# Slot schedule of the work-bank uses in the attention phase, and the load queue's waits around the early q1 stack

A Trainium2 kernel in raw Bass, reviewed for correctness before it was run.

## The reference

~~~python
import numpy as np
import jax
import jax.numpy as jnp
def _softmax(x, axis=-1):
    return jax.nn.softmax(x, axis=axis)
def _gelu(x):
    return jax.nn.gelu(x, approximate=True)
def _silu(x):
    return jax.nn.silu(x)
def _sigmoid(x):
    return jax.nn.sigmoid(x)
def _layernorm(x, axis=-1, eps=1e-05):
    m = jnp.mean(x, axis=axis, keepdims=True)
    v = jnp.var(x, axis=axis, keepdims=True)
    return (x - m) / jnp.sqrt(v + eps)
def _scatter_add(tgt, idx, src, axis=0):
    return tgt.at[idx].add(src)
def _segment_sum(src, seg, n):
    return jax.ops.segment_sum(src, seg, n)
kernel_name = 'mk_cond_seq_d2_seqx_r2_caf0f7'
def setup_inputs(seed: int=0):
    np.random.seed(seed)
    _w = jnp.asarray
    def _rec_inputs():
        import jax
        import jax.numpy as jnp
        _rk = jax.random.key(seed)
        x = 7.22e-05 + 1 * jax.random.normal(jax.random.fold_in(_rk, 1), (16, 512, 512), jnp.float32)
        _lenS = 512 - jax.random.randint(jax.random.fold_in(_rk, 7), (16,), 0, max(1, 512 // 4) + 1, jnp.int32)
        _lenS2 = 512 - jax.random.randint(jax.random.fold_in(_rk, 8), (16,), 0, max(1, 512 // 4) + 1, jnp.int32)
        cond_2048 = 0.00386106 + 1.00199 * jax.random.normal(jax.random.fold_in(_rk, 11), (16, 1024), jnp.float32)
        _validS = jnp.arange(512)[None, :] < _lenS[:, None]
        _validS2 = jnp.arange(512)[None, :] < _lenS2[:, None]
        _causal = jnp.tril(jnp.ones((512, 512), dtype=bool))
        mask_BxS_ff1 = jnp.where(jnp.ones((16, 512), dtype=bool), 1.0, 0.0).astype(jnp.float32)
        mask_BxSx1_fk1 = jnp.where(jnp.ones((16, 512, 1), dtype=bool), 1.0, 0.0).astype(jnp.float32)
        return (x, cond_2048, mask_BxS_ff1, mask_BxSx1_fk1)
    x, cond_2048, mask_BxS_ff1, mask_BxSx1_fk1 = _rec_inputs()
    def _L0_cond_setup():
        import jax, jax.numpy as jnp
        import numpy as np
        B, T, D, H, TE = (8, 512, 512, 16, 1024)
        LN_EPS = 1e-05
        def layer_norm(x, w, b):
            m = jnp.mean(x, axis=-1, keepdims=True)
            v = jnp.var(x, axis=-1, keepdims=True)
            return (x - m) / jnp.sqrt(v + LN_EPS) * w + b
        key = jax.random.key(seed)
        ks = jax.random.split(key, 8)
        s = lambda k, sh: jax.random.normal(k, sh, jnp.float32) * 0.02
        return dict(x=jax.random.normal(ks[0], (B, T, D), jnp.float32), emb=jax.random.normal(ks[1], (B, TE), jnp.float32), src_mask=jnp.ones((B, T), jnp.float32), norm_w=jnp.ones((D,), jnp.float32), norm_b=jnp.zeros((D,), jnp.float32), q_w=s(ks[2], (D, D)), q_b=jnp.zeros((D,), jnp.float32), k_w=s(ks[3], (D, D)), k_b=jnp.zeros((D,), jnp.float32), v_w=s(ks[4], (D, D)), v_b=jnp.zeros((D,), jnp.float32), emb_w=s(ks[5], (TE, 2 * D)), emb_b=jnp.zeros((2 * D,), jnp.float32), sb_norm_w=jnp.ones((D,), jnp.float32), sb_norm_b=jnp.zeros((D,), jnp.float32), out_w=s(ks[6], (D, D)), out_b=jnp.zeros((D,), jnp.float32))
    _L0_cond_all = _L0_cond_setup()
    _L0_cond_in = {k: v for k, v in _L0_cond_all.items() if k in ('norm_w', 'norm_b', 'q_w', 'q_b', 'k_w', 'k_b', 'v_w', 'v_b', 'emb_w', 'emb_b', 'sb_norm_w', 'sb_norm_b', 'out_w', 'out_b')}
    del _L0_cond_all
    def _L1_cond_setup():
        import jax, jax.numpy as jnp
        import numpy as np
        B, T, D, H, TE = (4, 1024, 512, 8, 1024)
        EPS = 1e-05
        def _ln(x, w, b):
            m = jnp.mean(x, axis=-1, keepdims=True)
            v = jnp.mean((x - m) ** 2, axis=-1, keepdims=True)
            return (x - m) * jax.lax.rsqrt(v + EPS) * w + b
        key = jax.random.key(seed)
        ks = jax.random.split(key, 16)
        s = 0.02
        inp = {'x': jax.random.normal(ks[0], (B, T, D), jnp.float32), 'emb': jax.random.normal(ks[1], (B, TE), jnp.float32), 'src_mask': (jax.random.uniform(ks[2], (B, T, 1)) > 0.2).astype(jnp.float32), 'num_head': H, 'ln_w': jnp.ones((D,), jnp.float32), 'ln_b': jnp.zeros((D,), jnp.float32), 'Wq': jax.random.normal(ks[3], (D, D), jnp.float32) * s, 'bq': jnp.zeros((D,), jnp.float32), 'Wk': jax.random.normal(ks[4], (D, D), jnp.float32) * s, 'bk': jnp.zeros((D,), jnp.float32), 'Wv': jax.random.normal(ks[5], (D, D), jnp.float32) * s, 'bv': jnp.zeros((D,), jnp.float32), 'W_emb': jax.random.normal(ks[6], (TE, 2 * D), jnp.float32) * s, 'b_emb': jnp.zeros((2 * D,), jnp.float32), 'ln2_w': jnp.ones((D,), jnp.float32), 'ln2_b': jnp.zeros((D,), jnp.float32), 'W_out': jax.random.normal(ks[7], (D, D), jnp.float32) * s, 'b_out': jnp.zeros((D,), jnp.float32)}
        return inp
    _L1_cond_all = _L1_cond_setup()
    _L1_cond_in = {k: v for k, v in _L1_cond_all.items() if k in ('ln_w', 'ln_b', 'Wq', 'bq', 'Wk', 'bk', 'Wv', 'bv', 'W_emb', 'b_emb', 'ln2_w', 'ln2_b', 'W_out', 'b_out')}
    del _L1_cond_all
    return {'x': x, 'cond_2048': cond_2048, 'mask_BxS_ff1': mask_BxS_ff1, 'mask_BxSx1_fk1': mask_BxSx1_fk1, 'L0_cond_norm_w': _L0_cond_in['norm_w'], 'L0_cond_norm_b': _L0_cond_in['norm_b'], 'L0_cond_q_w': _L0_cond_in['q_w'], 'L0_cond_q_b': _L0_cond_in['q_b'], 'L0_cond_k_w': _L0_cond_in['k_w'], 'L0_cond_k_b': _L0_cond_in['k_b'], 'L0_cond_v_w': _L0_cond_in['v_w'], 'L0_cond_v_b': _L0_cond_in['v_b'], 'L0_cond_emb_w': _L0_cond_in['emb_w'], 'L0_cond_emb_b': _L0_cond_in['emb_b'], 'L0_cond_sb_norm_w': _L0_cond_in['sb_norm_w'], 'L0_cond_sb_norm_b': _L0_cond_in['sb_norm_b'], 'L0_cond_out_w': _L0_cond_in['out_w'], 'L0_cond_out_b': _L0_cond_in['out_b'], 'L1_cond_ln_w': _L1_cond_in['ln_w'], 'L1_cond_ln_b': _L1_cond_in['ln_b'], 'L1_cond_Wq': _L1_cond_in['Wq'], 'L1_cond_bq': _L1_cond_in['bq'], 'L1_cond_Wk': _L1_cond_in['Wk'], 'L1_cond_bk': _L1_cond_in['bk'], 'L1_cond_Wv': _L1_cond_in['Wv'], 'L1_cond_bv': _L1_cond_in['bv'], 'L1_cond_W_emb': _L1_cond_in['W_emb'], 'L1_cond_b_emb': _L1_cond_in['b_emb'], 'L1_cond_ln2_w': _L1_cond_in['ln2_w'], 'L1_cond_ln2_b': _L1_cond_in['ln2_b'], 'L1_cond_W_out': _L1_cond_in['W_out'], 'L1_cond_b_out': _L1_cond_in['b_out']}
def reference(x, cond_2048, mask_BxS_ff1, mask_BxSx1_fk1, L0_cond_norm_w, L0_cond_norm_b, L0_cond_q_w, L0_cond_q_b, L0_cond_k_w, L0_cond_k_b, L0_cond_v_w, L0_cond_v_b, L0_cond_emb_w, L0_cond_emb_b, L0_cond_sb_norm_w, L0_cond_sb_norm_b, L0_cond_out_w, L0_cond_out_b, L1_cond_ln_w, L1_cond_ln_b, L1_cond_Wq, L1_cond_bq, L1_cond_Wk, L1_cond_bk, L1_cond_Wv, L1_cond_bv, L1_cond_W_emb, L1_cond_b_emb, L1_cond_ln2_w, L1_cond_ln2_b, L1_cond_W_out, L1_cond_b_out):
    import jax
    import jax.numpy as jnp
    def _L0_cond_ref(x, emb, src_mask, norm_w, norm_b, q_w, q_b, k_w, k_b, v_w, v_b, emb_w, emb_b, sb_norm_w, sb_norm_b, out_w, out_b):
        import jax, jax.numpy as jnp
        import numpy as np
        B, T, D, H, TE = (8, 512, 512, 16, 1024)
        LN_EPS = 1e-05
        def layer_norm(x, w, b):
            m = jnp.mean(x, axis=-1, keepdims=True)
            v = jnp.var(x, axis=-1, keepdims=True)
            return (x - m) / jnp.sqrt(v + LN_EPS) * w + b
        Bx, Tx, Dx = x.shape
        xn = layer_norm(x, norm_w, norm_b)
        q = (xn @ q_w + q_b).reshape(Bx, Tx, H, -1)
        k = (xn @ k_w + k_b).reshape(Bx, Tx, H, -1)
        att = jnp.einsum('bnhl,bmhl->bnmh', q, k)
        mask = src_mask.reshape(Bx, 1, Tx, 1)
        att = att + (1.0 - mask) * -1000000.0
        att = jax.nn.softmax(att, axis=2)
        v = ((xn @ v_w + v_b) * src_mask[:, :, None]).reshape(Bx, Tx, H, -1)
        y = jnp.einsum('bnmh,bmhl->bnhl', att, v).reshape(Bx, Tx, Dx)
        e = jax.nn.silu(emb) @ emb_w + emb_b
        scale, shift = jnp.split(e[:, None, :], 2, axis=2)
        h = layer_norm(y, sb_norm_w, sb_norm_b) * (1.0 + scale) + shift
        h = jax.nn.silu(h) @ out_w + out_b
        return x + h
    def _L1_cond_ref(x, emb, src_mask, num_head, ln_w, ln_b, Wq, bq, Wk, bk, Wv, bv, W_emb, b_emb, ln2_w, ln2_b, W_out, b_out):
        import jax, jax.numpy as jnp
        import numpy as np
        B, T, D, H, TE = (4, 1024, 512, 8, 1024)
        EPS = 1e-05
        def _ln(x, w, b):
            m = jnp.mean(x, axis=-1, keepdims=True)
            v = jnp.mean((x - m) ** 2, axis=-1, keepdims=True)
            return (x - m) * jax.lax.rsqrt(v + EPS) * w + b
        b, t, d = x.shape
        h = num_head
        dh = d // h
        xn = _ln(x, ln_w, ln_b)
        q = xn @ Wq + bq
        k = xn @ Wk + bk + (1.0 - src_mask) * -1000000.0
        q = jax.nn.softmax(q.reshape(b, t, h, dh), axis=-1)
        k = jax.nn.softmax(k.reshape(b, t, h, dh), axis=1)
        v = ((xn @ Wv + bv) * src_mask).reshape(b, t, h, dh)
        att = jnp.einsum('bnhd,bnhl->bhdl', k, v)
        y = jnp.einsum('bnhd,bhdl->bnhl', q, att).reshape(b, t, d)
        emb_out = (jax.nn.silu(emb) @ W_emb + b_emb)[:, None, :]
        scale, shift = jnp.split(emb_out, 2, axis=2)
        hh = _ln(y, ln2_w, ln2_b) * (1.0 + scale) + shift
        hh = jax.nn.silu(hh) @ W_out + b_out
        return x + hh
    x = _L0_cond_ref(x, cond_2048, mask_BxS_ff1, L0_cond_norm_w, L0_cond_norm_b, L0_cond_q_w, L0_cond_q_b, L0_cond_k_w, L0_cond_k_b, L0_cond_v_w, L0_cond_v_b, L0_cond_emb_w, L0_cond_emb_b, L0_cond_sb_norm_w, L0_cond_sb_norm_b, L0_cond_out_w, L0_cond_out_b)
    x = _L1_cond_ref(x, cond_2048, mask_BxSx1_fk1, 8, L1_cond_ln_w, L1_cond_ln_b, L1_cond_Wq, L1_cond_bq, L1_cond_Wk, L1_cond_bk, L1_cond_Wv, L1_cond_bv, L1_cond_W_emb, L1_cond_b_emb, L1_cond_ln2_w, L1_cond_ln2_b, L1_cond_W_out, L1_cond_b_out)
    return x
_drawn_inputs = setup_inputs
def setup_inputs(seed=0):
    import zlib
    import numpy as np
    out = dict(_drawn_inputs(seed))
    spreads = {'L0_cond_norm_w': (1.0, 0.2),
     'L0_cond_norm_b': (0.0, 0.1),
     'L0_cond_q_b': (0.0, 0.1),
     'L0_cond_k_b': (0.0, 0.8),
     'L0_cond_v_b': (0.0, 0.1),
     'L0_cond_emb_b': (0.0, 0.1),
     'L0_cond_sb_norm_w': (1.0, 0.2),
     'L0_cond_sb_norm_b': (0.0, 0.1),
     'L0_cond_out_b': (0.0, 0.1),
     'L1_cond_ln_w': (1.0, 0.2),
     'L1_cond_ln_b': (0.0, 0.1),
     'L1_cond_bq': (0.0, 0.8),
     'L1_cond_bk': (0.0, 0.8),
     'L1_cond_bv': (0.0, 0.1),
     'L1_cond_b_emb': (0.0, 0.1),
     'L1_cond_ln2_w': (1.0, 0.2),
     'L1_cond_ln2_b': (0.0, 0.299),
     'L1_cond_b_out': (0.0, 0.1)}
    factors = {'L1_cond_Wq': 8.0, 'L1_cond_Wk': 8.0}
    for name, (base, spread) in spreads.items():
        noise = np.random.default_rng([zlib.crc32(name.encode()), seed]).standard_normal(out[name].shape)
        drawn = base * np.exp(spread * noise) if base else spread * noise
        out[name] = jnp.asarray(drawn.astype(out[name].dtype))
    for name, factor in factors.items():
        out[name] = (out[name] * factor).astype(out[name].dtype)
    return out
~~~

## The kernel before

This version failed with a data race:

~~~text
PsumBankConflict: PSUM bank conflict (core 0): DVE READ(work_bank1) and the earlier PE WRITE(work_bank1) both use PSUM bank 7, partitions 0-31, and nothing orders them: the earlier instruction is PE instruction #257 and engine DVE is only synchronized with PE instructions through #254. Two engines may not access one 2048-byte PSUM bank within the same 32-partition quadrant at the same time, reads included and whether or not their bytes overlap (here partitions 0-127 on PE and 0-127 on DVE): the bank is one single-ported RAM per partition and the hardware does not arbitrate. On trn2 the NEFF runs to completion and NRT reports TRAINIUM_NC_ERROR_TYPE_PSUM_COLLISION (NRT_EXEC_COMPLETED_WITH_ERR, code 1004), a colliding read can return corrupted data and a colliding Activation or DVE write is mostly dropped; measured for every pairing of a PE write, an Activation read or write and a DVE read or write in one block, clean across quadrants and across banks. Order the two with a semaphore wait, or put them on different banks. (neuron-cc's scheduler fences such pairs, in a pass concourse does not run; Tile serializes the accesses to each PSUM bank.)
Prior Instruction I-1015 :  PE Matmult out=[dt.float32@work_bank1_set:[[512, 128], [1, 512]]] in=[dt.float32r@wv_lo_set+1536:[[2048, 128], [1, 512]], dt.float32r@xT_hi_set+1792:[[2048, 128], [1, 128]]] start_tensor_calc=False stop_tensor_calc=True tile_size=(128, 128) tile_position=(0, 0)  update:S[work_full]++1
[cut]
~~~

Parts that the change does not touch are left out, as marked.

~~~python
from contextlib import ExitStack
import concourse.bass as bass
from concourse import mybir
F32 = mybir.dt.float32
F32R = mybir.dt.float32r
ALU = mybir.AluOpType
ACT = mybir.ActivationFunctionType
AXX = mybir.AxisListType.X
P = 128
T = 512
D = 512
TT = T // P
KT = D // P
DH0 = 32
HG = P // DH0
NG = KT
SLOTS = TT * HG
LAG = 3
H0 = NG * HG
DH1 = 64
H1 = D // DH1
TE = 1024
CT = TE // P
EPS = 1e-5
BIG = 1000000.0
DMA = 16
ROWS_MAX = 98
ROWS_EXP = 100
B_ROWS = 2 * (TE // P + 2 * KT) + 3 * KT
def by_head(features):
    return features.rearrange("p (j m) -> p m j", j=HG)
def as_by_head(features):
    return features.rearrange("p (m j) -> p m j", j=HG)
def high_of_weight(act, raw, row_scale, hi, hi_done, src=lambda w: w, dst=lambda w: w):
    for kt in range(KT):
        if row_scale is None:
            act.activation(dst(hi[:, kt, :]), src(raw[:, kt, :]), ACT.Copy).then_inc(hi_done, 1)
        else:
            act.activation(dst(hi[:, kt, :]), src(raw[:, kt, :]), ACT.Copy, scale=row_scale[:, kt:kt + 1]
                           ).then_inc(hi_done, 1)
def low_of_weight(dve, raw, row_scale, hi, lo, hi_done, lo_done, src=lambda w: w, dst=lambda w: w):
    for kt in range(KT):
        dve.wait_ge(hi_done, kt + 1)
        high = dst(hi[:, kt, :].bitcast(F32))
        if row_scale is None:
            last = dve.tensor_tensor(dst(lo[:, kt, :]), src(raw[:, kt, :]), high, ALU.subtract)
        else:
            last = dve.scalar_tensor_tensor(out=dst(lo[:, kt, :]), in0=src(raw[:, kt, :]),
                                            scalar=row_scale[:, kt:kt + 1], in1=high,
                                            op0=ALU.mult, op1=ALU.subtract)
    last.then_inc(lo_done, 1)
class Shared:
    def __init__(self, nc, ctx, B):
        def sb(name, shape):
            return ctx.enter_context(nc.sbuf_tensor(name, shape, F32))
        self.ident = sb("ident", [P, P])
        self.film_a = [sb(f"film_a{i}", [P, KT, B]) for i in range(2)]
        self.film_b = [sb(f"film_b{i}", [P, KT, B]) for i in range(2)]
        self.mask1_col = sb("mask1_col", [P, TT, B])
        self.cols = sb("b_cols", [P, B_ROWS])
        self.eb = [self.cols[:, 16 * i:16 * i + 8] for i in range(2)]
        self.n2w = [self.cols[:, 16 * i + 8:16 * i + 12] for i in range(2)]
        self.n2b = [self.cols[:, 16 * i + 12:16 * i + 16] for i in range(2)]
        self.lnw, self.lnb, self.k_b = (self.cols[:, 32 + 4 * i:36 + 4 * i] for i in range(3))
def attention_phase(nc, shared, x, mask, mask1, norm_w, norm_b, q_w, q_b, k_w, k_b, v_w, v_b, cond, films, b_vectors,
                    yT_dram, sums_dram, mb_dram, mb1_dram):
    B = x.shape[0]
    with ExitStack() as ctx:
        def sb(name, shape, dt=F32):
            return ctx.enter_context(nc.sbuf_tensor(name, shape, dt))
        def bank(name):
            return ctx.enter_context(nc.psum_tensor(name, [P, 512], F32))
        def sem(name):
            return ctx.enter_context(nc.semaphore(name))
        w_hi = {n: sb(f"w{n}_hi", [P, KT, D], F32R) for n in "qkv"}
        w_lo = {n: sb(f"w{n}_lo", [P, KT, D], F32R) for n in "qkv"}
        q_stack = sb("q_stack", [P, NG, HG, T], F32R)
        k_stack = sb("k_stack", [P, NG, HG, T], F32R)
        probs = sb("probs", [P, TT, HG, T])
        probs_sum = sb("probs_sum", [P, HG, T])
        xT_hi = sb("xT_hi", [P, KT, T], F32R)
        xT_lo = sb("xT_lo", [P, KT, T], F32R)
        v_sb = sb("v_sb", [P, TT, D])
        x_sb = sb("x_sb", [P, TT, D])
        stage = {n: sb(f"{n}_stage", [P, 2, T], F32R) for n in "qk"}
        y_stage = sb("y_stage", [P, 2, T])
        sums_stage = sb("sums_stage", [P, T])
        negmax = sb("negmax", [P, SLOTS])
        shift = sb("shift", [SLOTS, 2, P], F32R)
        ident = shared.ident
        head_sel = sb("head_sel", [P, NG, DH0])
        small_rows = sb("small_rows", [2 * KT, P])
        small_cols = sb("small_cols", [P, 2 * KT])
        nw, nb = (small_cols[:, KT * i:KT * (i + 1)] for i in range(2))
        bias_cols = sb("bias_cols", [P, 2, NG])
        bias = {n: bias_cols[:, i, :] for i, n in enumerate("qk")}
        v_bias = sb("v_bias", [P, D])
        mask_col = sb("mask_col", [P, TT, B])
        raw_bias = probs_sum[:, 0:2, :]
        full_bias = probs_sum[:, 2:4, :]
        emb = [[part.rearrange("p c n -> p (c n)").rearrange("p (c n) -> p c n", c=2)
                for part in (x_sb[:, :, :], probs[:, 0, :, :], probs[:, 1, :, :], last)]
               for last in (v_sb[:, :, :], probs[:, 2, :, :])]
        cond_rows = v_sb[0:B, 0:2, :].rearrange("p a n -> p (a n)")
        b_rows = v_sb[0:B_ROWS, 2, 0:P]
        ones = y_stage[0:2, 0, :]
        condT = sb("condT", [P, CT, DH0])
        row_sel = sb("row_sel", [P, B])
        film_rows = raw_bias
        film_c = sb("film_c", [P, 2, KT, B])
        w_raw = {n: probs[:, i, :, :] for i, n in enumerate("qkv")}
        mb_full = probs[0:B, 3, 0, :]
        mb1_full = y_stage[0:B, 1, :]
        mask_full = sums_stage[0:B, :]
        mb = probs[0:B, 3, 1:3, :]
        nb_rep = probs[:, 3, 3, :].rearrange("p (k c) -> p k c", k=KT)
        stats = sb("stats", [P, TT, 6])
        mv = sb("mv", [P, TT, 2])
        var_eps = sb("var_eps", [P, TT])
        rstd = sb("rstd", [P, TT])
        minus_half = sb("minus_half", [P, TT])
        max_bank = [bank(f"max_bank{i}") for i in range(2)]
        exp_bank = [bank(f"exp_bank{i}") for i in range(2)]
        y_bank = bank("y_bank")
        sums_bank = bank("sums_bank")
        work_bank = [bank(f"work_bank{i}") for i in range(2)]
        ident_zero, ident_done = sem("ident_zero"), sem("ident_done")
        norm_in, bias_in, mask_in = sem("norm_in"), sem("bias_in"), sem("mask_in")
        cond_in, b_rows_in, emb_in = sem("cond_in"), sem("b_rows_in"), sem("emb_in")
        cond_act, cond_turned, condT_done = sem("cond_act"), sem("cond_turned"), sem("condT_done")
        film_full, film_copied, row_sel_done = sem("film_full"), sem("film_copied"), sem("row_sel_done")
        film_made, film_step = sem("film_made"), sem("film_step")
        ones_set, ones_in, head_sel_zero = sem("ones_set"), sem("ones_in"), sem("head_sel_zero")
        w_in = {n: sem(f"w{n}_in") for n in "qkv"}
        cols_made, cols_done = sem("cols_made"), sem("cols_done")
        nb_rep_done = sem("nb_rep_done")
        w_hi_done, w_split = {n: sem(f"w{n}_hi_done") for n in "qkv"}, sem("w_split")
        bias_made, bias_full, v_bias_done = sem("bias_made"), sem("bias_full"), sem("v_bias_done")
        bias_turned, bias_done = sem("bias_turned"), sem("bias_done")
        mb_step, mb_stored = sem("mb_step"), sem("mb_stored")
        x_in, ln_stats = sem("x_in"), sem("ln_stats")
        rstd_done, xhat_done = sem("rstd_done"), sem("xhat_done")
        work_full, work_read = sem("work_full"), sem("work_read")
        hi_done = sem("hi_done")
        stack_in = [sem(f"stack_in{g}") for g in range(NG)]
        shift_hi, shift_in = sem("shift_hi"), [sem(f"shift_in{g}") for g in range(NG)]
        max_full, max_done = sem("max_full"), sem("max_done")
        exp_full, exp_done = sem("exp_full"), sem("exp_done")
        probs_added, pv_done = sem("probs_added"), sem("pv_done")
        v_done, v_added = sem("v_done"), sem("v_added")
        y_read, y_stored = sem("y_read"), [sem(f"y_stored{i}") for i in range(2)]
        sums_full, sums_read, sums_stored = sem("sums_full"), sem("sums_read"), sem("sums_stored")
        def projections(g, last):
            early, late = (8, 9, 10, 11), (13, 14, 15, 15)
            pair = [("q", "q", (g + 2) % NG, (0, 1, 2, 3)), ("k", "k", (g + 2) % NG, (4, 5, 6, 7))]
            if g == 0:
                return pair + [("v2", "v", 2, early), ("v3", "v", 3, late)]
            if g == 1:
                return pair
            if last:
                return []
            if g == 2:
                return pair + [("q1", "q", 1, late)]
            return [("k", "k", 1, (0, 1, 2, 3)), ("v0", "v", 0, (5, 7, 8, 9)), ("v1", "v", 1, late)]
        X_TURNS = (8, 9, 11, 13)
        MAX_TURN = 11
        def uses_of(g, last):
            at = [(slots[0], name) for name, _, _, slots in projections(g, last)]
            if g == 1 and not last:
                at += [(k, f"x{tt}") for tt, k in enumerate(X_TURNS)]
            if not last or g < NG - 1:
                at += [(MAX_TURN, "m")]
            return [name for _, name in sorted(at)]
        FIRST_USES = [f"x{tt}" for tt in range(TT)] + ["q0", "k0", "q1", "k1", "m", "v0", "v1"]
        USES = sum(len(uses_of(g, False)) for g in range(NG))
        assert USES % 2 == 0
        def maxima(k):
            return range(min(k * 3 // 2, SLOTS), min((k + 1) * 3 // 2, SLOTS))
        def exp_of(b, g, k):
            if k >= LAG:
                return b, g, k - LAG
            return (b, g - 1, k - LAG + SLOTS) if g else (b - 1, NG - 1, k - LAG + SLOTS)
        def use(b, g, what, last=False):
            n = len(FIRST_USES) + sum(len(uses_of(h, last)) for h in range(g)) + uses_of(g, last).index(what)
            return n, b * USES + n
        def step_of(b, g):
            return b * NG + g
        STACK_DMAS = 2 * 3 + 1
        order = {n: dict(src=by_head, dst=as_by_head) if n in "qk" else {} for n in "qkv"}
        def add_probs(eng, s, mt, first=False):
            eng.wait_ge(exp_done, SLOTS * s + HG * (mt + 1))
            if mt == 1:
                if not first:
                    eng.wait_ge(sums_full, s)
                so_far = probs[:, 0, :, :]
            else:
                eng.wait_ge(probs_added, (TT - 1) * s + mt - 1)
                so_far = probs_sum[:, :, :]
            eng.tensor_tensor(probs_sum[:, :, :], so_far, probs[:, mt, :, :], ALU.add
                               ).then_inc(probs_added, 1)
        block = ctx.enter_context(nc.Block())
        @block.sync
        def _(sp):
            sp.dma_start(x_sb[:, :, :], x[0].rearrange("(t p) d -> p t d", p=P)).then_inc(x_in, DMA)
            for i, src in enumerate((norm_w, norm_b)):
                sp.dma_start(small_rows[KT * i:KT * (i + 1), :], src.rearrange("(t p) -> t p", p=P)
                             ).then_inc(norm_in, DMA)
            def load_weight(n, w):
                sp.dma_start(w_raw[n], w.rearrange("(t p) n -> p t n", p=P)).then_inc(w_in[n], DMA)
            def load_emb(i, part):
                sp.dma_start(emb[i][part], films[i][part * 2 * P:(part + 1) * 2 * P, :]
                             .rearrange("(c p) n -> p c n", p=P)).then_inc(emb_in, DMA)
            load_weight("q", q_w)
            sp.dma_start(mask_full, mask).then_inc(mask_in, DMA)
            sp.dma_start(mb1_full, mask1).then_inc(mask_in, DMA)
            load_weight("k", k_w)
            sp.dma_start(cond_rows, cond).then_inc(cond_in, DMA)
            for dst, src in ((raw_bias[:, 0, :], q_b), (raw_bias[:, 1, :], k_b), (v_bias[:, :], v_b)):
                sp.dma_start(dst, src.partition_broadcast(P)).then_inc(bias_in, DMA)
            load_weight("v", v_w)
            at = 0
            for v in b_vectors:
                n = v.shape[0] // P
                sp.dma_start(b_rows[at:at + n, :], v.rearrange("(t p) -> t p", p=P)).then_inc(b_rows_in, DMA)
                at += n
            sp.wait_ge(mb_step, 6)
            sp.dma_start(mb_dram, mb).then_inc(mb_stored, DMA)
            sp.dma_start(mb1_dram, mb1_full).then_inc(mb_stored, DMA)
            sp.wait_ge(mb_stored, 2 * DMA)
            def mask_rows(b, g):
                sp.dma_start(k_stack[96:98, g, :, :].bitcast(F32),
                             mb_dram[b].unsqueeze(1).broadcast_to([2, HG, T])).then_inc(stack_in[g], DMA)
            def stack(n, g):
                parts = {"q": (0, 1, 0), "k": (0, 0, 1)}[n]
                dst = {"q": q_stack, "k": k_stack}[n]
                for row, part in enumerate(parts):
                    sp.dma_start(dst[DH0 * row:DH0 * row + DH0, g, :, :].bitcast(F32),
                                 stage[n][:, part, :].bitcast(F32)).then_inc(stack_in[g], DMA)
            def shift_rows(b, g, count):
                sp.wait_ge(work_read, count)
                for part in range(2):
                    sp.dma_start(q_stack[ROWS_MAX + part:ROWS_MAX + part + 1, g, :, :].bitcast(F32),
                                 shift[:, part, :].bitcast(F32)).then_inc(shift_in[g], DMA)
            sp.wait_ge(ones_set, 1)
            for rows in (q_stack[96:98, :, :, :], k_stack[98:100, :, :, :]):
                sp.dma_start(rows.bitcast(F32).rearrange("p g j t -> p (g j) t"),
                             ones.unsqueeze(1).broadcast_to([2, NG * HG, T])).then_inc(ones_in, DMA)
            mask_rows(0, 0)
            mask_rows(0, 1)
            sp.wait_ge(work_full, TT)
            load_emb(0, 0)
            for i in range(2):
                sp.wait_ge(w_split, i + 1)
                sp.wait_ge(bias_made, i + 1)
                load_emb(0, 1 + i)
            sp.wait_ge(cols_made, 3)
            load_emb(0, 3)
            for g in range(2):
                for i, n in enumerate("qk"):
                    sp.wait_ge(work_read, TT + 2 * g + i + 1)
                    stack(n, g)
            sp.wait_ge(film_full, 1)
            sp.wait_ge(w_split, 3)
            sp.wait_ge(bias_made, 3)
            for part in range(4):
                load_emb(1, part)
            shift_rows(0, 0, FIRST_USES.index("m") + 1)
            def step(b, g, last=False, first=False):
                def copied(name):
                    sp.wait_ge(work_read, use(b, g, name, last)[1] + 1)
                has_next = not last or g < NG - 2
                s_b, s_g = (b, g + 2) if g + 2 < NG else (b + 1, g + 2 - NG)
                if has_next:
                    if not (first and g + 2 < NG):
                        sp.wait_ge(exp_full, SLOTS * (step_of(b, g) - 1))
                    mask_rows(s_b, s_g)
                if g == 2 and not last:
                    sp.wait_ge(work_full, use(b, 1, f"x{TT - 1}")[1] + 1)
                    if not (type(b) is int and b + 2 >= B):
                        load_x(b + 2)
                if has_next and g < NG - 1:
                    copied("q")
                    stack("q", s_g)
                if not (first and g == 0):
                    store_y(b, g - 1) if g else store_y(b - 1, NG - 1)
                if has_next:
                    copied("k")
                    stack("k", s_g)
                if g == 0 and not first:
                    store_sums(b - 1)
                if not last or g < NG - 1:
                    n_b, n_g = (b, g + 1) if g + 1 < NG else (b + 1, 0)
                    shift_rows(n_b, n_g, use(b, g, "m", last)[1] + 1)
                if g == 2 and not last:
                    sp.wait_ge(exp_full, SLOTS * step_of(b, g))
                    copied("q1")
                    stack("q", 1)
            def load_x(b):
                sp.dma_start(x_sb[:, :, :], x[b].rearrange("(t p) d -> p t d", p=P)).then_inc(x_in, DMA)
            def store_y(b, g):
                sp.wait_ge(y_read, step_of(b, g) + 1)
                sp.dma_start(yT_dram[b].rearrange("(j g l) t -> g j l t", j=HG, g=NG)[g], y_stage[:, g % 2, :]).then_inc(y_stored[g % 2], DMA)
            def store_sums(b):
                sp.wait_ge(sums_read, b + 1)
                for j in range(HG):
                    sp.dma_start(sums_dram[b][NG * j:NG * j + NG, :], sums_stage[DH0 * j:DH0 * j + NG, :]
                                 ).then_inc(sums_stored, DMA)
            sp.wait_ge(film_full, 2)
            load_x(1)
            for g in range(NG):
                step(0, g, first=True)
            with sp.Fori(1, B - 2) as b:
                for g in range(NG):
                    step(b, g)
            for g in range(NG):
                step(B - 2, g)
            for g in range(NG):
                step(B - 1, g, last=True)
            store_y(B - 1, NG - 1)
            store_sums(B - 1)
            for i in range(2):
                sp.wait_ge(y_stored[i], DMA * B * NG // 2)
            sp.wait_ge(sums_stored, DMA * HG * B)
        @block.gpsimd
        def _(pool):
            pool.memset(minus_half[:, :], -0.5).then_inc(ident_zero, 1)
            pool.memset(ident[:, :], 0.0).then_inc(ident_zero, 1)
            pool.wait_ge(ident_zero, 2)
            pool.affine_select(out=ident[:, :], in_=ident[:, :], compare_op=ALU.not_equal, fill=1.0,
                               base=0, pattern=[[-1, P]], channel_multiplier=1).then_inc(ident_done, 1)
            def inverse_deviation(b):
                pool.wait_ge(ln_stats, 3 * (b + 1))
                if not (type(b) is int and b == 0):
                    pool.wait_ge(xhat_done, TT * b)
                pool.tensor_tensor(rstd[:, :], var_eps[:, :], minus_half[:, :], ALU.pow).then_inc(rstd_done, 1)
            def step(b, g, first=False, last=False):
                s = step_of(b, g)
                if last and g == NG - 1:
                    return
                add_probs(pool, s, 1, first)
                add_probs(pool, s, 2)
                if g == 0 and not last:
                    inverse_deviation(b + 1)
                add_probs(pool, s, 3)
            inverse_deviation(0)
            for g in range(NG):
                step(0, g, first=(g == 0))
            with pool.Fori(1, B - 1) as b:
                for g in range(NG):
                    step(b, g)
            for g in range(NG):
                step(B - 1, g, last=True)
        @block.tensor
        def _(pe):
            def three_passes(out, lhs, rhs):
                n = 0
                for kt in range(KT):
                    for a, c in ((0, 0), (0, 1), (1, 0)):
                        last = pe.matmul(out, lhs(a, kt), rhs(c, kt), start=(n == 0), stop=(n == 3 * KT - 1))
                        n += 1
                return last
            wq_parts = {n: (w_hi[n], w_lo[n]) for n in "qkv"}
            xT = (xT_hi, xT_lo)
            def take_bank(n):
                static, number = n
                if static >= 2:
                    pe.wait_ge(work_read, number - 1)
                return work_bank[static % 2][:, :]
            def project_quarter(what, g, out, kt, first, stop):
                for i, (a, c) in enumerate(((0, 0), (0, 1), (1, 0))):
                    if what in "qk":
                        lhs, rhs = wq_parts[what][a][:, kt, g * P:(g + 1) * P], xT[c][:, kt, :]
                    else:
                        lhs, rhs = xT[c][:, kt, g * P:(g + 1) * P], wq_parts["v"][a][:, kt, :]
                    last = pe.matmul(out, lhs, rhs, start=(first and i == 0), stop=(stop and i == 2))
                if stop:
                    last.then_inc(work_full, 1)
            def transpose_x(tt, number):
                out = take_bank(number)
                for kt in range(KT):
                    last = pe.transpose(out[:, kt * P:(kt + 1) * P], x_sb[:, tt, kt * P:(kt + 1) * P], ident[:, :])
                last.then_inc(work_full, 1)
            def max_scores(b, g, m, first=False):
                j, nt = m // TT, m % TT
                if m == 0:
                    pe.wait_ge(stack_in[g], DMA * STACK_DMAS * (b + 1))
                if not (first and m < 2):
                    pe.wait_ge(max_done, SLOTS * step_of(b, g) + m - 1)
                pe.matmul(max_bank[m % 2][:, :], q_stack[0:ROWS_MAX, g, j, nt * P:(nt + 1) * P],
                          k_stack[0:ROWS_MAX, g, j, :], start=True, stop=True).then_inc(max_full, 1)
            def transpose_max(b, g, number):
                out = take_bank(number)
                pe.wait_ge(max_done, SLOTS * (step_of(b, g) + 1))
                pe.transpose(out[0:SLOTS, 0:P], negmax[:, :], ident[:, :]).then_inc(work_full, 1)
            def exp_scores(b, g, k, first=False):
                mt, j = k // HG, k % HG
                if k == 0:
                    pe.wait_ge(shift_in[g], 2 * DMA * (b + 1))
                if not (first and k < 2):
                    pe.wait_ge(exp_done, SLOTS * step_of(b, g) + k - 1)
                pe.matmul(exp_bank[k % 2][:, :], k_stack[0:ROWS_EXP, g, j, mt * P:(mt + 1) * P],
                          q_stack[0:ROWS_EXP, g, j, :], start=True, stop=True).then_inc(exp_full, 1)
            def weigh_values(b, g, mt):
                s = step_of(b, g)
                pe.wait_ge(exp_done, SLOTS * s + HG * (mt + 1))
                pe.wait_ge(v_done, TT * b + mt + 1)
                if mt == 0 and not (type(s) is int and s == 0):
                    pe.wait_ge(y_read, s)
                for j in range(HG):
                    last = pe.matmul(y_bank[DH0 * j:DH0 * (j + 1), :],
                                     v_sb[:, mt, P * j + DH0 * g:P * j + DH0 * (g + 1)],
                                     probs[:, mt, j, :], start=(mt == 0), stop=(mt == TT - 1))
                last.then_inc(pv_done, 1)
            def sum_probs(b, g):
                s = step_of(b, g)
                pe.wait_ge(probs_added, (TT - 1) * (s + 1))
                if type(s) is int and s == 0:
                    pe.wait_ge(film_step, 2)
                if g == 0 and not (type(b) is int and b == 0):
                    pe.wait_ge(sums_read, b)
                for j in range(HG):
                    last = pe.matmul(sums_bank[DH0 * j:DH0 * (j + 1), :], head_sel[:, g, :],
                                     probs_sum[:, j, :], start=(g == 0), stop=(g == NG - 1))
                last.then_inc(sums_full, 1)
            def bias_product(n, out):
                pe.wait_ge(w_in[n], DMA)
                for kt in range(KT):
                    last = pe.matmul(out[:, :], nb_rep[:, kt, :], w_raw[n][:, kt, :], start=(kt == 0), stop=(kt == KT - 1))
                last.then_inc(bias_made, 1)
            def film_products(i):
                pe.wait_ge(emb_in, DMA * 4 * (i + 1))
                for half, out in enumerate((sums_bank, y_bank)):
                    for c in range(CT // HG):
                        for j in range(HG):
                            last = pe.matmul(out[DH0 * j:DH0 * (j + 1), :], condT[:, HG * c + j, :],
                                             emb[i][2 * c + j // 2][:, j % 2, half * D:(half + 1) * D], start=(c == 0), stop=(c == CT // HG - 1))
                last.then_inc(film_full, 1)
            def film_columns(i):
                pe.wait_ge(film_copied, 2 * (i + 1))
                for dt in range(TE // P):
                    last = pe.matmul((exp_bank[1], sums_bank)[i][:, dt * B:(dt + 1) * B],
                                     film_rows.rearrange("p h n -> p (h n)")[:, dt * P:(dt + 1) * P], row_sel[:, :],
                                     start=True, stop=True)
                last.then_inc(film_made, 1)
            pe.wait_ge(ident_done, 1)
            pe.wait_ge(norm_in, 2 * DMA)
            pe.transpose(max_bank[0][:, 0:2 * KT], small_rows[:, :], ident[0:2 * KT, 0:2 * KT]).then_inc(cols_made, 1)
            pe.wait_ge(mask_in, 2 * DMA)
            for i, m in enumerate((mask_full, mb1_full)):
                for tt in range(TT):
                    last = pe.transpose(max_bank[1][:, (i * TT + tt) * B:(i * TT + tt + 1) * B], m[:, tt * P:(tt + 1) * P],
                                        ident[0:B, 0:B])
            last.then_inc(cols_made, 1)
            pe.wait_ge(cond_act, 1)
            for ct in range(CT):
                last = pe.transpose(y_bank[:, ct * B:(ct + 1) * B], cond_rows[:, ct * P:(ct + 1) * P], ident[0:B, 0:B])
            last.then_inc(cond_turned, 1)
            for tt in range(TT):
                pe.wait_ge(xhat_done, tt + 1)
                transpose_x(tt, (tt, tt))
# ... lines 461 to 482 left out
            pe.wait_ge(cols_done, 3)
            for m in range(SLOTS):
                max_scores(0, 0, m, first=True)
                if m == 2:
# ... lines 487 to 510 left out
            def step(b, g, last=False, first=False):
                banks = {}
                has_next = not last or g < NG - 1
                n_b, n_g = (b, g + 1) if g + 1 < NG else (b + 1, 0)
                for k in range(SLOTS):
                    if not (first and g == 0 and k < LAG):
                        exp_slot(*exp_of(b, g, k), first and g == 0)
                    if first and g == 0 and k == LAG:
                        film_columns(1)
                    if has_next:
                        for m in maxima(k)[:1]:
                            max_scores(n_b, n_g, m)
                        if k == MAX_TURN:
                            transpose_max(n_b, n_g, use(b, g, "m", last))
                    for name, what, tile, slots in projections(g, last):
# ... lines 526 to 545 left out
            for g in range(NG):
                step(B - 1, g, last=True)
            for e in range(SLOTS - LAG, SLOTS):
                exp_slot(B - 1, NG - 1, e)
            weigh_values(B - 1, NG - 1, TT - 1)
            sum_probs(B - 1, NG - 1)
        @block.scalar
        def _(act):
# ... lines 554 to 568 left out
            def exp(b, g, k, first=False):
                mt, j = k // HG, k % HG
                s = step_of(b, g)
                act.wait_ge(exp_full, SLOTS * s + k + 1)
                if j == 0 and not first:
                    act.wait_ge(pv_done, TT * (s - 1) + mt + 1)
                    act.wait_ge(probs_added, (TT - 1) * (s - 1) + max(mt, 1))
                act.activation(probs[:, mt, j, :], exp_bank[k % 2][:, :], ACT.Exp).then_inc(exp_done, 1)
            def copy_y(b, g):
                s = step_of(b, g)
                act.wait_ge(pv_done, TT * (s + 1))
                if not (type(b) is int and b == 0 and g < 2):
# ... lines 581 to 621 left out
            def step(b, g, last=False, first=False):
                for k in range(SLOTS):
                    if not (first and g == 0 and k < LAG):
                        exp_slot(*exp_of(b, g, k), first and g == 0)
# ... lines 626 to 647 left out
            for g in range(NG):
                step(B - 1, g, last=True)
            for e in range(SLOTS - LAG, SLOTS):
                exp_slot(B - 1, NG - 1, e)
            copy_y(B - 1, NG - 1)
            copy_sums(B - 1)
        @block.vector
        def _(dve):
# ... lines 656 to 682 left out
            def add_value_bias(b, mt, static, number):
                dve.wait_ge(work_full, number + 1)
                if not (type(b) is int and b == 0):
                    dve.wait_ge(pv_done, TT * (step_of(b, 0) - 1) + mt + 1)
                dve.tensor_tensor(v_sb[:, mt, :], work_bank[static % 2][:, :], v_bias[:, :], ALU.add
                                  ).then_inc(work_read, 1)
            def maximum(b, g, m):
                dve.wait_ge(max_full, SLOTS * step_of(b, g) + m + 1)
                dve.tensor_reduce(negmax[:, m:m + 1], max_bank[m % 2][:, :], AXX, ALU.max, negate=True
                                  ).then_inc(max_done, 1)
            def split_shift(b, g, static, number):
                s = step_of(b, g)
                dve.wait_ge(work_full, number + 1)
                if not (type(s) is int and s == 0):
                    p_b, p_g = (b, g - 1) if g else (b - 1, NG - 1)
                    dve.wait_ge(shift_in[p_g], 2 * DMA * (p_b + 1))
                dve.tensor_copy(shift[:, 0, :], work_bank[static % 2][0:SLOTS, 0:P]).then_inc(shift_hi, 1)
                dve.wait_ge(shift_hi, s + 1)
                dve.tensor_tensor(shift[:, 1, :], work_bank[static % 2][0:SLOTS, 0:P],
                                  shift[:, 0, :].bitcast(F32), ALU.subtract).then_inc(work_read, 1)
            dve.memset(ones, 1.0).then_inc(ones_set, 1)
# ... lines 704 to 771 left out
            n -= 1
            for m in range(SLOTS):
                maximum(0, 0, m)
                if m == 6:
# ... lines 776 to 798 left out
            HIGHS = 2 * NG + TT
# ... lines 800 to 802 left out
            def step(b, g, last=False):
                has_next = not last or g < NG - 1
                n_b, n_g = (b, g + 1) if g + 1 < NG else (b + 1, 0)
                for k in range(SLOTS):
                    if has_next:
                        for m in maxima(k):
# ... lines 809 to 817 left out
                    if k == 11 and (g == 0 or (g == NG - 1 and not last)):
                        mt = 2 if g == 0 else 0
                        add_value_bias(b if g == 0 else b + 1, mt, *use(b, g, f"v{mt}", last))
                    if has_next and k == MAX_TURN:
                        split_shift(n_b, n_g, *use(b, g, "m", last))
                    if g == 0 and not last and k == 13:
# ... lines 824 to 838 left out
            for mt in range(1, TT):
                add_probs(dve, step_of(B - 1, NG - 1), mt)
def projection_phase(nc, shared, x, out0_w, out0_b, q_w, q_b, k_w, v_w, v_b, out1_w, out1_b, yT_dram, sums_dram,
                     mb_dram, out):
    B = x.shape[0]
    SILUS = KT - 1
    with ExitStack() as ctx:
        def sb(name, shape, dt=F32):
            return ctx.enter_context(nc.sbuf_tensor(name, shape, dt))
        def sem(name):
            return ctx.enter_context(nc.semaphore(name))
        WEIGHTS = ("out0", "q", "k", "v", "out1")
# ... lines 851 to 885 left out
        RING = 6
        work_bank = [ctx.enter_context(nc.psum_tensor(f"b_work{i}", [P, 512], F32)) for i in range(RING)]
        sums_bank = ctx.enter_context(nc.psum_tensor("b_sums_bank", [P, 512], F32))
        att_bank = ctx.enter_context(nc.psum_tensor("b_att_bank", [P, 512], F32))
# ... lines 890 to 910 left out
        TILES = 4
        ORDER = tiles_of("KLAVMSH") + [("Q", 0), ("Q", 1)] + tiles_of("C") + [("Q", 2), ("Q", 3)] + tiles_of("XJY")
        FIRST = "ASCX"
        def order_of(kind):
            return [u for u in ORDER if not (kind == "first" and u[0] in "LM" or kind == "last" and u[0] in FIRST)]
        PER_ROW = len(ORDER)
# ... lines 917 to 1424 left out
_NAMES = ["x", "cond_2048", "mask_BxS_ff1", "mask_BxSx1_fk1", "L0_cond_norm_w", "L0_cond_norm_b", "L0_cond_q_w",
# ... lines 1426 to 1429 left out
def build(nc, i, out):
    B = i["x"].shape[0]
    yT_dram = nc.dram_tensor("yT_scratch", (B, D, T), F32, kind="Internal").ap()
    sums_dram = nc.dram_tensor("sums_scratch", (B, NG * HG, T), F32, kind="Internal").ap()
    mb0_dram = nc.dram_tensor("mask_bias0_scratch", (B, 2, T), F32, kind="Internal").ap()
    mb1_dram = nc.dram_tensor("mask_bias1_scratch", (B, T), F32, kind="Internal").ap()
# ... lines 1436 to 1448 left out
def kernel(**inputs):
# ... lines 1450 to 1454 left out
    for name in _NAMES:
        a = np.ascontiguousarray(inputs[name])
        arrays[f"in_{name}"] = a
        aps[name] = nc.dram_tensor(f"in_{name}", a.shape, mybir.dt.from_np(a.dtype), kind="ExternalInput").ap()
    out = nc.dram_tensor("out_x", arrays["in_x"].shape, F32, kind="ExternalOutput").ap()
# ... lines 1460 to 1463 left out
~~~

## The change

The attention phase shares two PSUM work banks among projections, x transposes and the transpose of the row maxima, numbering the uses so that `work_full` and `work_read` can be counted. The change moves the maxima's transpose to slot 12, so that the uses finish on the tensor engine in the order of their numbers and each wait stands for its own bank. It also drops the load queue's wait on `exp_full` before the q1 stack. The wait on the copied projection already implies that the old scores of that group have been computed.

~~~diff
--- before.py
+++ after.py
@@ -162,9 +162,9 @@
             if g == 2:
                 return pair + [("q1", "q", 1, late)]
             return [("k", "k", 1, (0, 1, 2, 3)), ("v0", "v", 0, (5, 7, 8, 9)), ("v1", "v", 1, late)]
         X_TURNS = (8, 9, 11, 13)
-        MAX_TURN = 11
+        MAX_TURN = 12
         def uses_of(g, last):
             at = [(slots[0], name) for name, _, _, slots in projections(g, last)]
             if g == 1 and not last:
                 at += [(k, f"x{tt}") for tt, k in enumerate(X_TURNS)]
@@ -291,9 +291,8 @@
                 if not last or g < NG - 1:
                     n_b, n_g = (b, g + 1) if g + 1 < NG else (b + 1, 0)
                     shift_rows(n_b, n_g, use(b, g, "m", last)[1] + 1)
                 if g == 2 and not last:
-                    sp.wait_ge(exp_full, SLOTS * step_of(b, g))
                     copied("q1")
                     stack("q", 1)
             def load_x(b):
                 sp.dma_start(x_sb[:, :, :], x[b].rearrange("(t p) d -> p t d", p=P)).then_inc(x_in, DMA)
~~~

## The check

The check is the build for the chip, then a run in the instruction-level simulator with its race detector on. The run must end, and the outputs must be finite and agree with the reference within bounds. The ways it can end:

A. it passes
B. a data race: two accesses to the same memory (SBUF, PSUM or DRAM) that nothing orders, a PSUM bank conflict among them
C. a semaphore race: a wait that different increments can meet, or an increment or clear that is not ordered with a wait and can change what the wait sees
D. deadlock or hang: instructions wait on each other for ever, whether the build finds the cycle, the simulator stops, or the run times out
E. NaN or inf turns up in an output or on the way
F. wrong values: finite, but they differ from the reference by more than the check allows
G. a read of memory that was never written or still holds another tile's data, or an access out of bounds
H. the build refuses the kernel: no space, an operand or instruction that the hardware rules do not allow, or a check of the builder such as low-precision accumulation
I. the chip stops the program with an error

## The review, before the run

**Cause of the earlier race.** At `MAX_TURN = 11` the numbering for g=0 is q(0), k(4), v2(8), m(11), v3(13). v2 runs over slots `(8, 9, 10, 11)`, and its `work_full` increment comes with the last quarter at slot 11. In the tensor loop, `transpose_max` at `k == MAX_TURN` stands before the projections of the same slot. So m incremented `work_full` first, and `dve.wait_ge(work_full, number + 1)` for v2 was met by m. This fits the report: the vector engine is synchronised through #254, the transpose, and #257 is the third matmul of v2's last quarter.

**Completion order with 12, each g.**
- g=0: q 3, k 7, v2 11, m 12, v3 15.
- g=1: q 3, k 7, x0 8, x1 9, x2 11, m 12, x3 13.
- g=2: q 3, k 7, m 12, q1 15.
- g=3: k 3, v0 9, m 12, v1 15.

All match `uses_of`, which sorts by first slot. No other use starts or ends at slot 12. The last row gives q, k, v2, m, v3; q, k, m; m; and nothing, which also match. `USES` stays 5+7+4+4 = 20, even, so the static bank parity holds across trips.

**Bank reuse.** `take_bank` waits `work_read >= number - 1`, so use n needs use n-2 read.
- In g=0, m needs k, and v3 needs v2, whose add is at vector slot 11.
- In g=3, m needs k, and v1 needs v0, also added at slot 11.
- In g=1, m needs x1, and x3 needs x2.

None of these waits for something the tensor engine issues later.

**Vector order of `work_read`.** The adds of v2 and v0 (`k == 11`) precede `split_shift` (`k == MAX_TURN`), so those are in order. The x tiles are the doubtful place. m used to precede x2 in the numbering; now x2 precedes m. The vector code for x2's low part is not shown. If it runs at `X_TURNS`, it comes at 11, before m at 12, as required. If it runs a slot or more late and after `split_shift`, m's increment would stand in for x2's read, and x3's transpose would overwrite a bank still being read. The other vector reads shown share the slot of the tensor work or follow it by a little, so the good order is the likelier one. This place deserves the least trust.

**Maxima.** `maxima(k)` ends with m=15 at k=10, so `negmax` is complete before the transpose at 12. The shift rows are needed only at k=3 of the next step, so a slot later is harmless. `split_shift` still waits for the previous `shift_in` before overwriting `shift`.

**Removed wait.** `stack("q", 1)` at step (b,2) overwrites `q_stack[0:96, 1]`. Its last readers are `exp_scores(b, 1, 13..15)`, run at k=0..2 of that step because `LAG = 3`. The q1 projection runs at slots 13 to 15 of the same step. The Trainium skill's TensorE page says that matmuls start and complete in program order, so q1's `work_full` follows those reads. `copied("q1")` then passes that through `work_read`. The dropped threshold 16·(4b+2) is therefore reached already. The next step's mask rows wait for the same value on their own.

**Stack counts.** `STACK_DMAS` = 7 is unchanged: three q, three k and one mask for each group and row. Batch b+1's q1 DMAs cannot start before the tensor engine has passed its `stack_in[1]` wait for batch b.

**Load of x.** `use(b, 1, "x3")` remains the last use of g=1, so the `work_full` wait before `load_x(b + 2)` still covers all four transposes.

**Deadlock.** The load queue waits for m, then q1, in the order they are produced. For g=1 the wait on m now also covers x2, which was transposed a slot earlier. No cycle is found.

**Shapes, dtypes, numerics.** These do not change. No read becomes uninitialised, and no allocation changes.

**Remaining risk.** The earlier run stopped in step (0,0), so it says nothing of the later steps, the runtime loop or the second phase.

A 0.68, B 0.17, C 0.03, D 0.04, E 0.01, F 0.04, G 0.01, H 0.01, I 0.01

Forecast: A

## The result

The version passed the check.

## Why

**The numbering against the order of completion.** `work_full` and `work_read` are plain counts, so a wait for use n is sound only if that use is among the first n + 1 to complete. Completion in numbered order ensures this. Eleven uses come first, 0 to 10. Step (0,0) then has q 11, k 12, v2 13, m 14 and v3 15.

The earlier try decides the cause. Its report names a write to `work_bank1` with `xT_hi_set+1792`. That is 3·512 + 256, so kt = 3 and tile 2. The other operand, `wv_lo_set+1536`, and `stop_tensor_calc=True` make it the closing matmul of v2. Use 13 is odd, so bank 1 fits as well.

At `MAX_TURN = 11` the transpose of the maxima stood before v2's last quarter in the same slot. It raised `work_full` to 14, the value for which v2's `dve.wait_ge(work_full, number + 1)` waits. Three matmuls follow, and #255 to #257 after #254 fits that. At 12, v2 ends at slot 11 and m follows it.

**The other groups.** Completion now runs:
- g=1: q, k, x0, x1, x2, m, x3
- g=2: q, k, m, q1
- g=3: k, v0, m, v1

Each is the order that `uses_of` gives. The constant moves the numbering, the tensor engine and the vector engine together. `USES` stays 20, so the bank parity holds in the runtime loop.

**x2 and m in g=1.** They have swapped numbers: x2 is 20 and m is 21. x3, number 22, reuses x2's bank and waits for `work_read` of 21. If the vector engine read m before x2, m's increment would reach 21 first, and x3 could overwrite x2 unread. The lines that read x2 are left out. That no race was reported in the passing run indicates that the order held there, though not by which line.

**The dropped wait on `exp_full`.** At g=2 its value was 16·(4b+2), the end of group 1's scores. Those last three matmuls run at k = 0, 1 and 2, because `LAG = 3`. The q1 projection runs from slot 13 on the same engine, and the Trainium skill's TensorE page says that matmuls complete in program order. `copied("q1")` waits for the read of that projection, so the early `stack("q", 1)` cannot overwrite rows still being read.

**Slips that would break it.**
- Moving v2's last quarter to slot 12 would bring the race back, since the transpose stands first in its slot (not run).
- Dropping `copied("q1")` along with the `exp_full` wait would let the DMA read a stage not yet filled (not run).

**Not settled.** The change has two parts and no run separates them. The earlier failure shows that the old slot was wrong. The pass shows only that the wait can go once the slot has moved. Whether removing it helps the speed is not shown.

## On a chip

The ordering rests on semaphores and on matmuls completing in program order, which the Trainium skill's TensorE page reports from chip traces, so that ordering should hold there too. The accuracy of the float32r high and low parts and of the `pow` on GpSimd on silicon, and the time gained, are supported by nothing shown.

## The review in hindsight

The review was right. The deciding step was listing the slot in which each use completes beside the order that `uses_of` gives, for all four groups, after tracing the old race to m completing before v2. Closing the dropped wait through `LAG = 3` and the tensor engine's order settled the second part.

It could have tied the old race down more firmly. It named #257 as the third matmul of v2's last quarter without citing the report's operands. The offsets `xT_hi_set+1792` and `wv_lo_set+1536`, with `stop_tensor_calc=True`, identify v2's closing matmul outright.

Its doubt about x2 and m was well placed: the swapped numbers would be a hazard if the vector engine read m first, and the lines that would settle it are left out.

## What to carry to other kernels

Where one counting semaphore serves several uses of shared banks, list the slot in which each use completes, not the slot in which it starts, and compare that list with the numbering. Two uses that touch in one slot are ordered by the code inside the slot, so read which comes first. Before dropping a wait, look for another wait whose producer follows the protected reads on the same engine, and check that this engine completes those instructions in program order, as is reported for matmuls, and that no other engine does such reads. Use operand offsets in a race report to name the exact tile.
